# A change to a kernel

A Trainium2 kernel in Tile. Each change is traced through the code before it is run; then its result is given, and at the end why.

## The inputs

From the reference program:

~~~python
kernel_name = 'mk_adaln_d1_jaxref_r4_ba4b26'
_drawn_inputs = setup_inputs
def setup_inputs(seed: int=0):
    np.random.seed(seed)
    _w = jnp.asarray
    def _L0_attn_setup():
        import jax, jax.numpy as jnp
        import numpy as np
        NUM_HEADS = 16
        key = jax.random.key(seed)
        k1, k2, k3, k4 = jax.random.split(key, 4)
        B, N, D = (4, 512, 256)
        inputs = jax.random.normal(k1, (B, N, D), dtype=jnp.float32)
        w_in = jax.random.normal(k2, (3 * D, D), dtype=jnp.float32) * D ** (-0.5)
        w_out = jax.random.normal(k3, (D, D), dtype=jnp.float32) * D ** (-0.5)
        b_out = jax.random.normal(k4, (D,), dtype=jnp.float32) * 0.02
        return {'inputs': inputs, 'w_in': w_in, 'w_out': w_out, 'b_out': b_out}
    _L0_attn_in = _L0_attn_setup()
    def _L0_ffn_setup():
        import jax, jax.numpy as jnp
        import numpy as np
        DIM = 256
        def _reference_tuple_inner(x, W_r, W_k, W_v, mu_r, mu_k):
            B, T, C = x.shape
            x_prev = jnp.concatenate([jnp.zeros((B, 1, C), x.dtype), x[:, :-1, :]], axis=1)
            xr = mu_r * x + (1.0 - mu_r) * x_prev
            xk = mu_k * x + (1.0 - mu_k) * x_prev
            r = jax.nn.sigmoid(jnp.einsum('btc,dc->btd', xr, W_r))
            k = jnp.einsum('btc,dc->btd', xk, W_k)
            k_act = jnp.square(jax.nn.relu(k))
            out = r * jnp.einsum('btc,dc->btd', k_act, W_v)
            new_state = x[:, -1, :]
            return (out, new_state)
        key = jax.random.key(seed)
        ks = jax.random.split(key, 6)
        B, T, C = (8, 512, DIM)
        x = jax.random.normal(ks[0], (B, T, C), dtype=jnp.float32)
        s = 1.0 / np.sqrt(C)
        W_r = jax.random.uniform(ks[1], (C, C), jnp.float32, -s, s)
        W_k = jax.random.uniform(ks[2], (C, C), jnp.float32, -s, s)
        W_v = jax.random.uniform(ks[3], (C, C), jnp.float32, -s, s)
        mu_r = jax.random.uniform(ks[4], (C,), jnp.float32)
        mu_k = jax.random.uniform(ks[5], (C,), jnp.float32)
        return {'x': x, 'W_r': W_r, 'W_k': W_k, 'W_v': W_v, 'mu_r': mu_r, 'mu_k': mu_k}
    _L0_ffn_in = _L0_ffn_setup()
    _L0_c = _w((lambda *s: np.random.randn(*s).astype(np.float32) * 0.05)(8, 256))
    _L0_wmod = _w((lambda *s: np.random.randn(*s).astype(np.float32) * 0.05)(256, 6 * 256) * 256 ** (-0.5))
    _d = {'L0_attn_inputs': _L0_attn_in['inputs'], 'L0_attn_w_in': _L0_attn_in['w_in'], 'L0_attn_w_out': _L0_attn_in['w_out'], 'L0_attn_b_out': _L0_attn_in['b_out'], 'L0_ffn_W_r': _L0_ffn_in['W_r'], 'L0_ffn_W_k': _L0_ffn_in['W_k'], 'L0_ffn_W_v': _L0_ffn_in['W_v'], 'L0_ffn_mu_r': _L0_ffn_in['mu_r'], 'L0_ffn_mu_k': _L0_ffn_in['mu_k'], 'L0_c': _L0_c, 'L0_wmod': _L0_wmod}
    _x0 = _d['L0_attn_inputs']
    _d['L0_attn_inputs'] = jax.random.normal(jax.random.fold_in(jax.random.key(seed), 1), (8, 1024, 256), dtype=_x0.dtype)
    del _x0
    return _d
def setup_inputs(seed=0):
    import zlib
    import numpy as np
    out = dict(_drawn_inputs(seed))
    spreads = {}
    factors = {'L0_attn_b_out': 25.454,
     'L0_ffn_W_r': 8.0,
     'L0_ffn_W_k': 3.02,
     'L0_ffn_W_v': 2.769,
     'L0_ffn_mu_r': 8.0,
     'L0_ffn_mu_k': 5.006}
    for name, (base, spread) in spreads.items():
        noise = np.random.default_rng([zlib.crc32(name.encode()), seed]).standard_normal(out[name].shape)
        drawn = base * np.exp(spread * noise) if base else spread * noise
        out[name] = jnp.asarray(drawn.astype(out[name].dtype))
    for name, factor in factors.items():
        out[name] = (out[name] * factor).astype(out[name].dtype)
    return out
~~~

## The kernel

This version passes the check below. Lines that stand in the diff are not repeated here, as marked.

~~~python
from contextlib import ExitStack
import concourse.bass as bass
import concourse.tile as tile
from concourse import mybir
from concourse.masks import make_identity
from concourse._compat import with_exitstack
F32 = mybir.dt.float32
AF = mybir.ActivationFunctionType
ALU = mybir.AluOpType
AX = mybir.AxisListType
PSUM = bass.MemoryType.PSUM
P = 128
B, N, D = 8, 1024, 256
H, HD = 16, 16
DC = D // P
CW = 512
NC = N // CW
NT = CW // P
HG = 4
NG = H // HG
ST = 32
SP = 8
EPS = 1e-5
SCALE = HD**-0.5
MASKED = -1e30
VW = H * (HD + 1) + ST - HD - 1
KEPT = 6
DIAGONAL = [(0,), (1,), (2, 3)]
STEPS = (
    [(0, i, True) for i in DIAGONAL]
    + [(1, (i,), False) for i in range(NT)]
    + [(1, i, True) for i in DIAGONAL]
)
FIRST, WHOLE, LAST = range(3), range(3, 7), range(7, 10)
LAG = len(STEPS)
GROUP_ENDS = {2: (0, 1, 2), 4: (3, 4), 6: (5, 6), 9: (7, 8, 9)}
@with_exitstack
def adaln_block(
    ctx: ExitStack,
    tc: tile.TileContext,
    x: bass.AP,
    wqk: bass.AP,
    wv: bass.AP,
    wo: bass.AP,
    b_out: bass.AP,
    w_r: bass.AP,
    w_k: bass.AP,
    w_v: bass.AP,
    mu_r: bass.AP,
    mu_k: bass.AP,
    cT: bass.AP,
    wmod: bass.AP,
    out: bass.AP,
):
    nc = tc.nc
    const = ctx.enter_context(tc.tile_pool(name="const", bufs=1))
    sb = ctx.enter_context(tc.tile_pool(name="sb", bufs=1))
    dram = ctx.enter_context(tc.tile_pool(name="dram", bufs=1, space=bass.MemoryType.DRAM))
    ps_t = ctx.enter_context(tc.tile_pool(name="ps_t", bufs=4, space=PSUM))
# ... lines 60 to 80 stand in the diff
    def tokens(ap, b, c):
# ... lines 82 to 99 stand in the diff
    for c in range(DC):
# ... lines 101 to 118 stand in the diff
    wo_sb = load(wo, D, "wo_sb")
    wr_sb = load(w_r, D, "wr_sb")
    wk_sb = load(w_k, D, "wk_sb")
# ... lines 122 to 189 stand in the diff
                start=(c == 0),
                stop=(c == DC - 1),
# ... lines 192 to 211 stand in the diff
        def __call__(self):
            self.f()
    def both(*fs):
        def f():
            for g in fs:
                g()
        return f
    def halves(f):
        return [Item(lambda: f(0)), Item(lambda: f(1))]
    def statistics(xt, S, tag, half):
        if half == 0:
            S["st"] = sb.tile([P, NT, 6], F32, tag="st", bufs=2, name=f"st{tag}")
            S["mv"] = sb.tile([P, NT, 2], F32, tag="mv", bufs=2, name=f"mv{tag}")
# ... lines 225 to 240 stand in the diff
                S["rs"][:, t : t + 1],
                ALU.subtract,
                ALU.mult,
            )
# ... lines 245 to 254 stand in the diff
            bias=modT[:, shift, d, b : b + 1],
            scale=modT[:, scale, d, b : b + 1],
        )
# ... lines 258 to 264 stand in the diff
                    start=(d == 0),
                    stop=(d == DC - 1),
                )
    def prep(b, c):
        S = A[b, c]
        def stats(half):
            statistics(S["xa"], S, f"a{b}_{c}", half)
        def norm(half):
            normalise(S["xa"], S, f"a{b}_{c}", half)
            if half == 0:
# ... lines 275 to 281 stand in the diff
            transposed(S["h"], S["hT"][:, d, :], b, d, SHIFT_A, SCALE_A, f"pta{b}_{c}_{d}")
        def qk(n, half):
# ... lines 284 to 290 stand in the diff
                    start=(d == 0),
                    stop=(d == DC - 1),
# ... lines 293 to 321 stand in the diff
                pv.rearrange("p (t h e) -> p t h e", t=2, e=HD),
            )
        return [
            *halves(stats),
            *halves(norm),
            Item(both(lambda: turn(0), lambda: turn(1)), 1),
            Item(both(lambda: qk(0, 0), lambda: qk(1, 0)), 1),
            Item(both(lambda: v(0), lambda: v(2)), 1),
            Item(both(lambda: qk(0, 1), lambda: qk(1, 1)), 1),
        ]
    def maxima(u, k, half):
        c, tiles, diagonal = STEPS[k]
        V = U[u]
        q, kk = q_of[u % KEPT], k_of[u % KEPT]
        if ("max", c) not in V:
            V["max", c] = sb.tile(
                [P, c + 1, HG * NT], F32, tag=f"max{c}", bufs=2, name=f"max{u}_{c}"
            )
        mx = V["max", c][:, 0 if diagonal else 1]
        js = (2 * half, 2 * half + 1)
        pp = ps_s.tile([P, 2, CW], F32, tag="s", name=f"pp{u}_{k}_{half}")
        parts, at = [], 0
        for i in tiles:
            t = NT - 1 - i if diagonal else i
            n = (t + 1) * P if diagonal else CW
            parts.append((t, slice(at, at + n)))
            at += n
        def products(m):
            if m >= len(parts):
                return
            t, cols = parts[m]
            q0 = c * CW + t * P
# ... lines 354 to 360 stand in the diff
                    start=True,
                    stop=True,
                )
        def largest():
            if diagonal:
# ... lines 366 to 391 stand in the diff
        for i in tiles:
            lo = i * P if diagonal else 0
            parts.append((c * NT + i if diagonal else i, lo, slice(at, at + CW - lo)))
            at += CW - lo
        return parts, at
    def weights(u, k, half):
        c, _, diagonal = STEPS[k]
        V = U[u]
        q, kk = q_of[u % KEPT], k_of[u % KEPT]
        js = (2 * half, 2 * half + 1)
        pw = [ps_t.tile([P, CW], F32, tag="t", name=f"pw{u}_{k}_{j}") for j in js]
        parts, total = parts_of(k)
        def products(m):
            if m >= len(parts):
                return
# ... lines 407 to 413 stand in the diff
                    start=True,
                    stop=True,
                )
# ... lines 417 to 427 stand in the diff
                    compare_op=ALU.is_ge,
                    fill=0.0,
                    base=0,
                    channel_multiplier=-1,
                )
            V["w", k, half] = w
        return products, exponentials
    def attend(u, k):
        c = STEPS[k][0]
        V = U[u]
        b, g = divmod(u, NG)
        po = bank(f"po{u}_{k}")
        parts = [(at, *part) for at in GROUP_ENDS[k] for part in parts_of(at)[0]]
# ... lines 441 to 447 stand in the diff
                    start=m == 0,
                    stop=m == len(parts) - 1,
# ... lines 450 to 458 stand in the diff
        S = A[b, c]
# ... lines 460 to 508 stand in the diff
            normalise(S["x"], S, f"b{b}_{c}", half)
        def turn(d):
# ... lines 511 to 534 stand in the diff
                    S["h2T"][:, d, :CW],
                    ALU.mult,
                    ALU.add,
                )
        def receptance(t0):
# ... lines 540 to 551 stand in the diff
                    start=(d == 0),
                    stop=(d == DC - 1),
                )
# ... lines 555 to 570 stand in the diff
            Item(bias),
            Item(both(lambda: project(0), lambda: project(2)), 1),
            *halves(stats),
            *halves(norm),
            Item(lambda: turn(0), 1),
            Item(lambda: turn(1), 1),
            Item(mix),
            Item(lambda: mixed(0)),
            Item(lambda: mixed(1)),
            Item(both(lambda: receptance(0), lambda: receptance(2)), 1),
            Item(both(lambda: key(0), lambda: key(1)), 1),
            Item(both(lambda: value(0), lambda: value(2)), 1),
        ]
# ... lines 584 to 589 stand in the diff
                parts.append((half, weights(*T, half)))
            if S:
                parts.append((half, maxima(*S, half if alone else 1 - half)))
        for half in range(1 if alone else 2):
            some = [p for at, p in parts if alone or at == half]
            for m in range(2):
                for products, _ in some:
                    products(m)
            for _, after in some:
                after()
        while soon and soon[0][0] <= now:
            soon.pop(0)[1]()
        for f in fill:
            f()
        if T1 and T1[1] in GROUP_ENDS:
            finish(T1, now)
        if S:
# ... lines 607 to 613 stand in the diff
        attend(u, k)
        c = STEPS[k][0]
        if k == ends[u, c][-1]:
# ... lines 617 to 625 stand in the diff
        done = [0] * len(lists)
        for at, slot in enumerate(slots):
            taken = (at - 1) % len(STEPS) in GROUP_ENDS
            lag = [len(a) * (at + 1) / n - d for (a, n), d in zip(lists, done)]
            for n in sorted(range(len(lists)), key=lambda n: -lag[n]):
                items, over = lists[n]
                if done[n] == len(items) or lag[n] <= -1:
                    continue
                f, late = items[done[n]], lag[n] > 2.5 or at >= over - 1
                if f.pe and taken and not late:
                    continue
                if not f.pe and lag[n] <= 0:
                    continue
                taken = taken or f.pe
                slot.append(f)
                done[n] += 1
        for (items, _), d in zip(lists, done):
            slots[-1] += items[d:]
        return slots
    n_fill = NG * len(STEPS)
    units = [(u, k) for u in range(B * NG) for k in range(len(STEPS))]
    order_s, order_t = list(units), list(units)
    y, z = B * NG - 2, B * NG - 1
    order_s[-2 * LAG :] = [
        *[(y, k) for k in (*FIRST, *WHOLE)],
        *[(z, k) for k in FIRST],
        *[(y, k) for k in LAST],
        *[(z, k) for k in (*LAST, *WHOLE)],
    ]
    order_t[-2 * LAG :] = [
        *[(y, k) for k in FIRST],
        *[(z, k) for k in FIRST],
        *[(y, k) for k in (*WHOLE, *LAST)],
        *[(z, k) for k in (*WHOLE, *LAST)],
    ]
    ends = {}
    for u, k in order_t:
        ends.setdefault((u, STEPS[k][0]), []).append(k)
    slots = [[] for _ in range(len(units) + LAG)]
    def fill(items, first, last):
# ... lines 666 to 675 stand in the diff
        before = []
        if b < B - 1:
            two = prep(b + 1, 0), prep(b + 1, 1)
            before = [*two[0][:-1], *two[1][:-1], two[0][-1], two[1][-1]]
        if b < B - 1:
            some = spread([(after, n_fill - 1), (before, n_fill - LAG - 1)])
            for n, fs in enumerate(some):
                slots[at + n] += fs
        else:
# ... lines 685 to 692 stand in the diff
        compare_op=ALU.is_ge,
        fill=MASKED,
# ... lines 695 to 703 stand in the diff
        f()
    modulation(0)
# ... lines 706 to 716 stand in the diff
            order_t[now - LAG - 1] if now > LAG else None,
            order_s[now] if now < len(order_s) else None,
            now,
            f,
# ... lines 721 to 726 stand in the diff
def kernel(
    L0_attn_inputs,
    L0_attn_w_in,
    L0_attn_w_out,
    L0_attn_b_out,
    L0_ffn_W_r,
    L0_ffn_W_k,
    L0_ffn_W_v,
    L0_ffn_mu_r,
    L0_ffn_mu_k,
    L0_c,
    L0_wmod,
):
    import numpy as np
    import concourse.bacc as bacc
    from concourse.bass_utils import run_bass_kernel_spmd
    w_in = np.asarray(L0_attn_w_in)
    qk = np.zeros((2, H, ST, D), w_in.dtype)
    qk[:, :, :HD] = w_in[: 2 * D].reshape(2, H, HD, D)
    given = {
        "x": L0_attn_inputs,
        "wqk": qk.reshape(2 * H * ST, D).T,
        "wv": w_in[2 * D :].T,
        "wo": np.asarray(L0_attn_w_out).T,
        "b_out": L0_attn_b_out,
        "w_r": np.asarray(L0_ffn_W_r).T,
        "w_k": np.asarray(L0_ffn_W_k).T,
        "w_v": np.asarray(L0_ffn_W_v).T,
        "mu_r": L0_ffn_mu_r,
        "mu_k": L0_ffn_mu_k,
        "cT": np.asarray(L0_c).T,
        "wmod": L0_wmod,
    }
    nc = bacc.Bacc("TRN2", target_bir_lowering=False, num_devices=1)
    arrays, args = {}, []
    for name, a in given.items():
        a = np.ascontiguousarray(a)
        arrays[f"in_{name}"] = a
        args.append(
            nc.dram_tensor(
                f"in_{name}", a.shape, mybir.dt.from_np(a.dtype), kind="ExternalInput"
            ).ap()
        )
    args.append(nc.dram_tensor("out_0", (B, N, D), F32, kind="ExternalOutput").ap())
    with tile.TileContext(nc) as tc:
        adaln_block(tc, *args)
    r = run_bass_kernel_spmd(nc, [arrays], core_ids=[0])
    return r.results[0]["out_0"]
~~~

## The check

Each version is built for the chip and then run in the instruction-level simulator with its race detector on. The run must end, and the outputs must be finite and agree with the reference within bounds. A version can fail by a data race, a semaphore race, a deadlock, NaN or inf, wrong values, a read of memory that it has not written, or a refusal by the build. The simulator fills memory that was never written with NaN and refuses most reads of bytes that still belong to an earlier tile. Tile gives a tile its slot at its first write; tiles of one tag take their slots in the order in which the code first writes them, while other ready work may be reordered; a deadlock over slots is found when the kernel is built.

## Change 1, to the kernel above

~~~diff
--- before.py
+++ after.py
@@ -60,21 +60,38 @@
     ps_s = ctx.enter_context(tc.tile_pool(name="ps_s", bufs=2, space=PSUM))
     def bank(name):
         return ps_t.tile([P, CW], F32, tag="t", name=name)
-    issued = []
-    def in_order(f):
-        def g(*args, **kwargs):
-            i = f(*args, **kwargs).ins
-            if issued:
-                tc.add_manual_dep(
-                    i,
-                    issued[-1].name,
-                    mybir.DependencyInfo(
-                        mybir.DependencyClass.NoSync, mybir.DependencyReason.DATA
-                    ),
-                    reason="in order",
-                )
-            issued[:] = [i]
-        return g
+    issued = {}
+    strict = [False]
+    class InOrder:
+        def __init__(self, engine, always=False):
+            self.engine, self.always = engine, always
+        def __getattr__(self, name):
+            f = getattr(self.engine, name)
+            def g(*args, **kwargs):
+                made = f(*args, **kwargs)
+                if self.always or strict[0]:
+                    before = issued.get(id(self))
+                    if before:
+                        tc.add_manual_dep(
+                            made.ins,
+                            before.name,
+                            mybir.DependencyInfo(
+                                mybir.DependencyClass.NoSync, mybir.DependencyReason.DATA
+                            ),
+                            reason="in order",
+                        )
+                    issued[id(self)] = made.ins
+                return made
+            return g
+    pe, dve, act = InOrder(nc.tensor, True), InOrder(nc.vector), InOrder(nc.scalar)
+    pool, sync = InOrder(nc.gpsimd), InOrder(nc.sync)
+    clock = [-1]
+    due = []
+    def later(f):
+        if strict[0]:
+            due.append((clock[0] + 1, f))
+        else:
+            f()
     A = {(b, c): {} for b in range(B) for c in range(NC)}
     G = [dict() for _ in range(B)]
     U = [dict() for _ in range(B * NG)]
@@ -82,18 +99,18 @@
         return ap[b, c * CW : (c + 1) * CW, :].rearrange("(t p) d -> p t d", p=P)
     def load_xa(b, c):
         A[b, c]["xa"] = sb.tile([P, NT, D], F32, tag="xa", name=f"xa{b}_{c}")
-        nc.sync.dma_start(A[b, c]["xa"], tokens(x, b, c))
+        sync.dma_start(A[b, c]["xa"], tokens(x, b, c))
     load_xa(0, 0)
     def load(ap, cols, name):
         t = const.tile([P, DC, cols], F32, tag=name, name=name)
-        nc.sync.dma_start(t, ap.rearrange("(c p) e -> p c e", p=P))
+        sync.dma_start(t, ap.rearrange("(c p) e -> p c e", p=P))
         return t
     scT = load(cT, B, "scT")
     wm = []
     for n, k in enumerate((0, 1, 3, 4)):
         wm.append(sb.tile([P, DC, D], F32, tag="w", bufs=8, name=f"wm{n}"))
         if n < 2:
-            nc.sync.dma_start(
+            sync.dma_start(
                 wm[n], wmod[:, k * D : (k + 1) * D].rearrange("(c p) e -> p c e", p=P)
             )
     padded = []
@@ -101,18 +118,18 @@
         padded.append(
             sb.tile([P, 2 * H, ST], F32, tag=("step", "mix")[c], name=f"padded{c}")
         )
-        nc.sync.dma_start(
+        sync.dma_start(
             padded[c], wqk[c * P : (c + 1) * P, :].rearrange("p (h e) -> p h e", e=ST)
         )
     for n, k in ((2, 3), (3, 4)):
-        nc.sync.dma_start(
+        sync.dma_start(
             wm[n], wmod[:, k * D : (k + 1) * D].rearrange("(c p) e -> p c e", p=P)
         )
     wqk_sb = const.tile([P, DC, 2 * D], F32, tag="wqk_sb", name="wqk_sb")
     wv_sb = load(wv, D, "wv_sb")
     wgate = const.tile([P, DC, 2, D], F32, tag="wgate", name="wgate")
     for n, k in enumerate((2, 5)):
-        nc.sync.dma_start(
+        sync.dma_start(
             wgate[:, :, n, :],
             wmod[:, k * D : (k + 1) * D].rearrange("(c p) e -> p c e", p=P),
         )
@@ -122,68 +139,77 @@
     wfv_sb = load(w_v, D, "wfv_sb")
     mus = const.tile([P, 2, DC], F32, tag="mus", name="mus")
     for n, mu in enumerate((mu_r, mu_k)):
-        nc.sync.dma_start(mus[:, n, :], mu.rearrange("(c p) -> p c", p=P))
+        sync.dma_start(mus[:, n, :], mu.rearrange("(c p) -> p c", p=P))
     b_bc = const.tile([P, D], F32, tag="b_bc", name="b_bc")
-    nc.sync.dma_start(b_bc, b_out.partition_broadcast(P))
+    sync.dma_start(b_bc, b_out.partition_broadcast(P))
     ident = const.tile([P, P], F32, tag="ident", name="ident")
     make_identity(nc, ident)
     m_half = const.tile([P, NT], F32, tag="m_half", name="m_half")
-    nc.gpsimd.memset(m_half, -0.5)
+    pool.memset(m_half, -0.5)
     q_of, k_of = [], []
     for u in range(KEPT):
         q_of.append(const.tile([P, N], F32, tag=f"q{u}", name=f"q{u}"))
         k_of.append(const.tile([P, N], F32, tag=f"k{u}", name=f"k{u}"))
     zero = const.tile([P, 1], F32, tag="zero", name="zero")
     one = const.tile([P, 1], F32, tag="one", name="one")
-    nc.gpsimd.memset(zero, 0.0)
-    nc.gpsimd.memset(one, 1.0)
+    pool.memset(zero, 0.0)
+    pool.memset(one, 1.0)
     def clear_strips(u, engine=None):
         if engine is None:
-            nc.scalar.copy(q_of[u], zero.to_broadcast([P, N]))
-            nc.scalar.copy(k_of[u], one.to_broadcast([P, N]))
+            act.copy(q_of[u], zero.to_broadcast([P, N]))
+            act.copy(k_of[u], one.to_broadcast([P, N]))
         else:
             engine.memset(q_of[u], 0.0)
             engine.memset(k_of[u], 1.0)
-    zeros = const.tile([HG, P], F32, tag="zeros", name="zeros")
     v_of = []
     for n in range(2 * NC):
         v_of.append(const.tile([P, NT, VW], F32, tag=f"v{n}", name=f"v{n}"))
+    padded_of = [
+        [dram.tile([2 * HG, ST, CW], F32, tag=f"pad{n}{m}", name=f"pad{n}{m}") for m in range(2)]
+        for n in range(2)
+    ]
+    def clear_dram():
+        for n, of in enumerate((q_of[2], k_of[2])):
+            for m in range(2):
+                sync.dma_start(padded_of[n][m][:, HD:, :], of[:, :CW])
     def clear_v(n):
         to = v_of[n].rearrange("p t e -> p (t e)")
-        nc.scalar.copy(to, one.to_broadcast([P, NT * VW]))
+        act.copy(to, one.to_broadcast([P, NT * VW]))
+    def strips(t):
+        return t.rearrange("(j s) n -> j s n", s=ST)
     def row_of(t):
-        return t.rearrange("(j s) n -> j s n", s=ST)[:, HD, :]
+        return strips(t)[:, HD, :]
     def v_tile(b, i):
         return v_of[(b * NC + i // NT) % (2 * NC)][:, i % NT]
     modT = const.tile([P, 4, DC, B], F32, tag="modT", name="modT")
     sg = const.tile([P, DC, B], F32, tag="sg", name="sg")
-    nc.scalar.activation(sg, scT, AF.Tanh, scale=0.5)
-    nc.vector.tensor_scalar(sg, sg, 1.0, 0.5, ALU.add, ALU.mult)
-    nc.vector.tensor_mul(scT, scT, sg)
+    act.activation(sg, scT, AF.Tanh, scale=0.5)
+    dve.tensor_scalar(sg, sg, 1.0, 0.5, ALU.add, ALU.mult)
+    dve.tensor_mul(scT, scT, sg)
     def modulation(n0):
         pm = bank(f"pm{n0}")
         for n in (n0, n0 + 1):
             for f in range(DC):
                 at = ((n - n0) * DC + f) * B
                 for c in range(DC):
-                    in_order(nc.tensor.matmul)(
+                    pe.matmul(
                         pm[:, at : at + B],
                         wm[n][:, c, f * P : (f + 1) * P],
                         scT[:, c, :],
                         start=(c == 0),
                         stop=(c == DC - 1),
                     )
-        nc.vector.tensor_copy(
+        dve.tensor_copy(
             modT[:, n0 : n0 + 2].rearrange("p k f b -> p (k f b)"), pm[:, : 2 * DC * B]
         )
-        nc.vector.tensor_scalar_add(modT[:, n0 + 1], modT[:, n0 + 1], 1.0)
+        dve.tensor_scalar_add(modT[:, n0 + 1], modT[:, n0 + 1], 1.0)
     SHIFT_A, SCALE_A, SHIFT_B, SCALE_B = range(4)
     def gates(b):
         scb = sb.tile([P, DC, P], F32, tag="over", bufs=2, name=f"scb{b}")
-        nc.gpsimd.tensor_copy(scb, scT[:, :, b : b + 1].to_broadcast([P, DC, P]))
+        pool.tensor_copy(scb, scT[:, :, b : b + 1].to_broadcast([P, DC, P]))
         pg = bank(f"pg{b}")
         for c in range(DC):
-            in_order(nc.tensor.matmul)(
+            pe.matmul(
                 pg,
                 scb[:, c, :],
                 wgate[:, c].rearrange("p n e -> p (n e)"),
@@ -192,20 +218,20 @@
             )
         both = sb.tile([P, 2, 2 * D], F32, tag="h", bufs=2, name=f"gates{b}")
         sign, gate = both[:, 0, :], both[:, 1, :]
-        nc.vector.tensor_scalar(sign, pg, 0.0, 2.0, ALU.is_ge, ALU.mult)
-        nc.scalar.activation(gate, pg, AF.Abs)
-        nc.gpsimd.tensor_scalar_max(gate, gate, 0.25)
-        nc.vector.scalar_tensor_tensor(gate, sign, -1.0, gate, ALU.add, ALU.mult)
-        nc.vector.tensor_scalar_mul(gate[:, D:], gate[:, D:], 0.5)
+        dve.tensor_scalar(sign, pg, 0.0, 2.0, ALU.is_ge, ALU.mult)
+        act.activation(gate, pg, AF.Abs)
+        pool.tensor_scalar_max(gate, gate, 0.25)
+        dve.scalar_tensor_tensor(gate, sign, -1.0, gate, ALU.add, ALU.mult)
+        dve.tensor_scalar_mul(gate[:, D:], gate[:, D:], 0.5)
         G[b]["wo"] = sb.tile([P, DC, D], F32, tag="wob", bufs=2, name=f"wob{b}")
         G[b]["wv"] = sb.tile([P, DC, D], F32, tag="wvb", bufs=2, name=f"wvb{b}")
         G[b]["bias"] = sb.tile([P, D], F32, tag="biasb", bufs=2, name=f"biasb{b}")
         for n, (to, of) in enumerate(((G[b]["wo"], wo_sb), (G[b]["wv"], wfv_sb))):
             for c in range(DC):
-                nc.gpsimd.tensor_mul(
+                pool.tensor_mul(
                     to[:, c, :], of[:, c, :], gate[:, n * D : (n + 1) * D]
                 )
-        nc.gpsimd.tensor_mul(G[b]["bias"], b_bc, gate[:, :D])
+        pool.tensor_mul(G[b]["bias"], b_bc, gate[:, :D])
     class Item:
         def __init__(self, f, pe=0):
             self.f, self.pe = f, pe
@@ -225,16 +251,16 @@
             S["rs"] = sb.tile([P, NT], F32, tag="rs", bufs=2, name=f"rs{tag}")
         st, mv, rs = S["st"], S["mv"], S["rs"]
         for t in (2 * half, 2 * half + 1):
-            nc.vector.bn_stats(st[:, t, :], xt[:, t, :])
-            nc.vector.bn_aggr(mv[:, t, :], st[:, t, :])
+            dve.bn_stats(st[:, t, :], xt[:, t, :])
+            dve.bn_aggr(mv[:, t, :], st[:, t, :])
         if half:
-            nc.vector.tensor_scalar_add(rs, mv[:, :, 1], EPS)
-            nc.gpsimd.tensor_tensor(rs, rs, m_half, ALU.pow)
+            dve.tensor_scalar_add(rs, mv[:, :, 1], EPS)
+            pool.tensor_tensor(rs, rs, m_half, ALU.pow)
     def normalise(xt, S, tag, half):
         if half == 0:
             S["h"] = sb.tile([P, NT, D], F32, tag="h", bufs=2, name=f"h{tag}")
         for t in (2 * half, 2 * half + 1):
-            nc.vector.tensor_scalar(
+            dve.tensor_scalar(
                 S["h"][:, t, :],
                 xt[:, t, :],
                 S["mv"][:, t, 0:1],
@@ -245,10 +271,10 @@
     def transposed(h, to, b, d, shift, scale, name):
         pt = bank(name)
         for t in range(NT):
-            in_order(nc.tensor.transpose)(
+            pe.transpose(
                 pt[:, t * P : (t + 1) * P], h[:, t, d * P : (d + 1) * P], ident
             )
-        nc.scalar.activation(
+        act.activation(
             to,
             pt,
             AF.Identity,
@@ -258,7 +284,7 @@
     def rows(to, lhs, rhs, ts):
         for n, t in enumerate(ts):
             for d in range(DC):
-                in_order(nc.tensor.matmul)(
+                pe.matmul(
                     to[:, n * D : (n + 1) * D],
                     lhs[:, d, t * P : (t + 1) * P],
                     rhs[:, d, :],
@@ -275,7 +301,7 @@
                 return
             nxt = b * NC + c + 1
             if nxt < B * NC:
-                load_xa(nxt // NC, nxt % NC)
+                later(lambda: load_xa(nxt // NC, nxt % NC))
         def turn(d):
             if d == 0:
                 S["hT"] = sb.tile([P, DC, CW], F32, tag="hT", bufs=2, name=f"hT{b}_{c}")
@@ -284,7 +310,7 @@
             pq = bank(f"pq{b}_{c}_{n}_{half}")
             at = n * D + half * P
             for d in range(DC):
-                in_order(nc.tensor.matmul)(
+                pe.matmul(
                     pq,
                     wqk_sb[:, d, at : at + P],
                     S["hT"][:, d, :],
@@ -293,29 +319,38 @@
                 )
             w = sb.tile([P, CW], F32, tag="qk", bufs=2, name=f"qk{b}_{c}_{n}_{half}")
             if n == 0:
-                nc.scalar.mul(w, pq, SCALE)
+                act.mul(w, pq, SCALE)
             else:
-                nc.scalar.copy(w, pq)
-            for g2 in range(2):
-                to = (q_of, k_of)[n][(b * NG + 2 * half + g2) % KEPT]
-                queue = nc.scalar if n and b == 0 else nc.sync
-                if n == 0 and b * NG + 2 * half + g2 >= KEPT:
-                    nc.sync.dma_start(
-                        row_of(to)[:, c * CW : (c + 1) * CW].rearrange(
-                            "j (t q) -> j t q", q=P
-                        ),
-                        zeros.unsqueeze(1).to_broadcast([HG, NT, P]),
-                    )
-                for j in range(HG):
-                    queue.dma_start(
-                        to[j * ST : j * ST + HD, c * CW : (c + 1) * CW],
-                        w[(g2 * HG + j) * HD : (g2 * HG + j + 1) * HD, :],
-                    )
+                act.copy(w, pq)
+            def to_strips():
+                queue = act if n else sync
+                for g2 in range(2):
+                    to = (q_of, k_of)[n][(b * NG + 2 * half + g2) % KEPT]
+                    for j in range(HG):
+                        queue.dma_start(
+                            to[j * ST : j * ST + HD, c * CW : (c + 1) * CW],
+                            w[(g2 * HG + j) * HD : (g2 * HG + j + 1) * HD, :],
+                        )
+            def by_dram():
+                scratch = padded_of[n][half]
+                sync.dma_start(scratch[:, :HD, :], w)
+                def read():
+                    for g2 in range(2):
+                        to = (q_of, k_of)[n][(b * NG + 2 * half + g2) % KEPT]
+                        sync.dma_start(
+                            to[:, c * CW : (c + 1) * CW],
+                            scratch[g2 * HG : (g2 + 1) * HG].rearrange("h s n -> (h s) n"),
+                        )
+                later(read)
+            if strict[0]:
+                later(by_dram)
+            else:
+                to_strips()
         def v(t0):
             pv = bank(f"pv{b}_{c}_{t0}")
             rows(pv, S["hT"], wv_sb, (t0, t0 + 1))
             to = v_of[(b * NC + c) % (2 * NC)]
-            nc.scalar.copy(
+            act.copy(
                 to[:, t0 : t0 + 2, : H * (HD + 1)].rearrange(
                     "p t (h e) -> p t h e", e=HD + 1
                 )[:, :, :, :HD],
@@ -354,7 +389,7 @@
             k0 = c * CW if diagonal else 0
             for n2, j in enumerate(js):
                 rs = slice(j * ST, (j + 1) * ST)
-                in_order(nc.tensor.matmul)(
+                pe.matmul(
                     pp[:, n2, cols],
                     q[rs, q0 : q0 + P],
                     kk[rs, k0 : k0 + cols.stop - cols.start],
@@ -366,26 +401,31 @@
                 blocks = len(parts)
                 lo = parts[0][1].stop - P
                 on = pp[:, :, lo : lo + blocks * P].rearrange("p h (m q) -> p h m q", q=P)
-                nc.vector.tensor_add(
+                dve.tensor_add(
                     on, on, mask.unsqueeze(1).unsqueeze(1).to_broadcast([P, 2, blocks, P])
                 )
             for t, cols in parts:
                 to = mx[:, t * HG + js[0] : t * HG + js[0] + 2]
-                nc.vector.tensor_reduce(to, pp[:, :, cols], AX.X, ALU.max)
+                dve.tensor_reduce(to, pp[:, :, cols], AX.X, ALU.max)
         return products, largest
+    def join(u, c):
+        V = U[u]
+        if c:
+            mx = V["max", c]
+            dve.tensor_max(mx[:, 0], mx[:, 0], mx[:, 1])
     def subtract(u, c):
         V = U[u]
         mx = V["max", c]
-        if c:
-            nc.vector.tensor_max(mx[:, 0], mx[:, 0], mx[:, 1])
         pt = bank(f"pmx{u}_{c}")
         for t in range(NT):
-            in_order(nc.tensor.transpose)(
+            pe.transpose(
                 pt[:HG, t * P : (t + 1) * P], mx[:, 0, t * HG : (t + 1) * HG], ident
             )
         row = sb.tile([HG, CW], F32, tag="mrow", name=f"mrow{u}_{c}")
-        nc.scalar.mul(row, pt[:HG, :], -1.0)
-        nc.sync.dma_start(row_of(q_of[u % KEPT])[:, c * CW : (c + 1) * CW], row)
+        act.mul(row, pt[:HG, :], -1.0)
+        later(
+            lambda: sync.dma_start(row_of(q_of[u % KEPT])[:, c * CW : (c + 1) * CW], row)
+        )
     def parts_of(k):
         c, tiles, diagonal = STEPS[k]
         parts, at = [], 0
@@ -407,7 +447,7 @@
             kt, lo, cols = parts[m]
             for n2, j in enumerate(js):
                 rs = slice(j * ST, (j + 1) * ST)
-                in_order(nc.tensor.matmul)(
+                pe.matmul(
                     pw[n2][:, cols],
                     kk[rs, kt * P : (kt + 1) * P],
                     q[rs, c * CW + lo : (c + 1) * CW],
@@ -417,11 +457,11 @@
         def exponentials():
             w = sb.tile([P, 2, CW], F32, tag="w", bufs=8, name=f"w{u}_{k}_{half}")
             for n2 in range(2):
-                nc.scalar.activation(w[:, n2, :total], pw[n2][:, :total], AF.Exp)
+                act.activation(w[:, n2, :total], pw[n2][:, :total], AF.Exp)
             if diagonal:
                 blocks = len(parts)
                 on = w.rearrange("p h (m q) -> p h m q", q=CW // 2)[:, :, :blocks, :P]
-                nc.gpsimd.affine_select(
+                pool.affine_select(
                     out=on,
                     in_=on,
                     pattern=[[0, 2], [0, blocks], [1, P]],
@@ -441,7 +481,7 @@
         ws = {(at, half): V.pop(("w", at, half)) for at in GROUP_ENDS[k] for half in range(2)}
         for m, (at, kt, lo, cols) in enumerate(parts):
             for j in range(HG):
-                in_order(nc.tensor.matmul)(
+                pe.matmul(
                     po[j * ST : (j + 1) * ST, lo:],
                     v_tile(b, kt)[:, (g * HG + j) * (HD + 1) :][:, :ST],
                     ws[at, j // 2][:, j % 2, cols],
@@ -450,9 +490,9 @@
                 )
         if ("o", c) not in V:
             V["o", c] = sb.tile([P, CW], F32, tag="o", bufs=3, name=f"o{u}_{c}")
-            nc.scalar.copy(V["o", c], po)
+            act.copy(V["o", c], po)
         else:
-            nc.vector.tensor_add(V["o", c], V["o", c], po)
+            dve.tensor_add(V["o", c], V["o", c], po)
     def gather(u, c):
         V = U[u]
         b, g = divmod(u, NG)
@@ -460,49 +500,50 @@
         if g == 0:
             S["oT"] = sb.tile([P, DC, CW], F32, tag=f"oT{c}", bufs=2, name=f"oT{b}_{c}")
         if g % 2 == 0:
-            S["sums"] = dram.tile([2 * HG, CW], F32, tag="sums", bufs=4, name=f"sums{u}_{c}")
-        nc.sync.dma_start(
-            S["sums"][(g % 2) * HG : (g % 2 + 1) * HG, :], row_of(V["o", c])
-        )
-        for j in range(HG):
-            at = (g % 2) * HG * HD + j * HD
-            nc.sync.dma_start(
-                S["oT"][at : at + HD, g // 2, :], V["o", c][j * ST : j * ST + HD, :]
-            )
+            S["od"] = dram.tile([2 * HG, ST, CW], F32, tag="od", bufs=4, name=f"od{u}_{c}")
+        od = S["od"][(g % 2) * HG : (g % 2 + 1) * HG]
+        sync.dma_start(od.rearrange("h s n -> (h s) n"), V["o", c])
+        at = (g % 2) * HG * HD
+        later(
+            lambda: sync.dma_start(S["oT"][at : at + HG * HD, g // 2, :], od[:, :HD, :])
+        )
     def spread_sums(b, c, d):
         S = A[b, c]
         S["few", d] = sb.tile([2 * HG * SP, CW // SP], F32, tag="few", bufs=2, name=f"few{b}_{c}_{d}")
-        nc.sync.dma_start(S["few", d], S["sums"].rearrange("h (s q) -> (h s) q", s=SP))
+        sync.dma_start(S["few", d], S["od"][:, HD, :].rearrange("h (s q) -> h s q", s=SP))
     def invert(b, c, d):
+        few = A[b, c]["few", d]
+        dve.reciprocal(few, few)
+    def write_over(b, c, d):
         S = A[b, c]
-        few = S["few", d]
-        nc.vector.reciprocal(few, few)
         over = dram.tile([2 * HG, CW], F32, tag="over", bufs=4, name=f"over{b}_{c}_{d}")
-        nc.sync.dma_start(over.rearrange("h (s q) -> (h s) q", s=SP), few)
+        sync.dma_start(over.rearrange("h (s q) -> (h s) q", s=SP), S["few", d])
+        S["overs", d] = over
+    def read_over(b, c, d):
+        S = A[b, c]
         S["over", d] = sb.tile([P, CW], F32, tag="over", bufs=2, name=f"ov{b}_{c}_{d}")
-        for h in range(2 * HG):
-            nc.sync.dma_start(
-                S["over", d][h * HD : (h + 1) * HD, :],
-                over[h, :].partition_broadcast(HD),
-            )
+        sync.dma_start(
+            S["over", d],
+            S["overs", d].unsqueeze(1).to_broadcast([2 * HG, HD, CW]),
+        )
     def divide(b, c, d):
         S = A[b, c]
-        nc.gpsimd.tensor_mul(S["oT"][:, d, :], S["oT"][:, d, :], S["over", d])
+        pool.tensor_mul(S["oT"][:, d, :], S["oT"][:, d, :], S["over", d])
     def post(b, c):
         S = A[b, c]
         before = {}
         def load_xb():
             S["x"] = sb.tile([P, NT, D], F32, tag="xb", bufs=2, name=f"xb{b}_{c}")
-            nc.sync.dma_start(S["x"], tokens(x, b, c))
+            sync.dma_start(S["x"], tokens(x, b, c))
         def bias():
             for t in range(NT):
-                nc.gpsimd.tensor_add(S["x"][:, t, :], S["x"][:, t, :], G[b]["bias"])
+                pool.tensor_add(S["x"][:, t, :], S["x"][:, t, :], G[b]["bias"])
         def flat(t0):
             return S["x"][:, t0 : t0 + 2, :].rearrange("p t e -> p (t e)")
         def project(t0):
             py = bank(f"py{b}_{c}_{t0}")
             rows(py, S["oT"], G[b]["wo"], (t0, t0 + 1))
-            nc.vector.tensor_add(flat(t0), flat(t0), py)
+            dve.tensor_add(flat(t0), flat(t0), py)
         def stats(half):
             statistics(S["x"], S, f"b{b}_{c}", half)
         def norm(half):
@@ -511,24 +552,24 @@
             if d == 0:
                 S["h2T"] = sb.tile([P, DC, CW + 1], F32, tag="h2T", name=f"h2T{b}_{c}")
                 if c == 0:
-                    nc.gpsimd.memset(S["h2T"][:, :, 0:1], 0.0)
+                    pool.memset(S["h2T"][:, :, 0:1], 0.0)
                 else:
-                    nc.gpsimd.tensor_copy(S["h2T"][:, :, 0:1], A[b, 0]["edge"])
+                    pool.tensor_copy(S["h2T"][:, :, 0:1], A[b, 0]["edge"])
             to = S["h2T"][:, d, 1:]
             transposed(S["h"], to, b, d, SHIFT_B, SCALE_B, f"ptb{b}_{c}_{d}")
         def mix():
             if c == 0:
                 S["edge"] = sb.tile([P, DC, 1], F32, tag="edge", name=f"edge{b}")
-                nc.gpsimd.tensor_copy(S["edge"], S["h2T"][:, :, CW:])
+                pool.tensor_copy(S["edge"], S["h2T"][:, :, CW:])
             S["step"] = sb.tile([P, DC, CW], F32, tag="step", name=f"step{b}_{c}")
             S["mix"] = sb.tile([P, DC, CW], F32, tag="mix", name=f"mix{b}_{c}")
             for d in range(DC):
-                nc.gpsimd.tensor_sub(
+                pool.tensor_sub(
                     S["step"][:, d, :], S["h2T"][:, d, 1:], S["h2T"][:, d, :CW]
                 )
         def mixed(n):
             for d in range(DC):
-                nc.vector.scalar_tensor_tensor(
+                dve.scalar_tensor_tensor(
                     (S["mix"], S["step"])[n][:, d, :],
                     S["step"][:, d, :],
                     mus[:, n, d : d + 1],
@@ -540,12 +581,12 @@
             pr = bank(f"pr{b}_{c}_{t0}")
             rows(pr, S["mix"], wr_sb, (t0, t0 + 1))
             r = sb.tile([P, CW], F32, tag="r", bufs=2, name=f"r{b}_{c}_{t0}")
-            nc.scalar.activation(r, pr, AF.Tanh, scale=0.5)
+            act.activation(r, pr, AF.Tanh, scale=0.5)
             S["r", t0] = r
         def key(e):
             pk = bank(f"pk{b}_{c}_{e}")
             for d in range(DC):
-                in_order(nc.tensor.matmul)(
+                pe.matmul(
                     pk,
                     wk_sb[:, d, e * P : (e + 1) * P],
                     S["step"][:, d, :],
@@ -555,16 +596,16 @@
             if e == 0:
                 S["ka"] = sb.tile([P, DC, CW], F32, tag="mix", name=f"ka{b}_{c}")
             ka = S["ka"][:, e, :]
-            nc.scalar.activation(ka, pk, AF.Relu)
-            nc.gpsimd.tensor_mul(ka, ka, ka)
+            act.activation(ka, pk, AF.Relu)
+            pool.tensor_mul(ka, ka, ka)
         def value(t0):
             pv = bank(f"pkv{b}_{c}_{t0}")
             rows(pv, S["ka"], G[b]["wv"], (t0, t0 + 1))
             r = S["r", t0]
-            nc.vector.scalar_tensor_tensor(r, r, 1.0, pv, ALU.add, ALU.mult)
-            nc.gpsimd.tensor_add(flat(t0), flat(t0), r)
+            dve.scalar_tensor_tensor(r, r, 1.0, pv, ALU.add, ALU.mult)
+            pool.tensor_add(flat(t0), flat(t0), r)
             if t0:
-                nc.sync.dma_start(tokens(out, b, c), S["x"])
+                later(lambda: sync.dma_start(tokens(out, b, c), S["x"]))
         return [
             Item(load_xb),
             *([Item(lambda: gates(b), 1)] if c == 0 else []),
@@ -584,6 +625,10 @@
     soon = []
     def step(T, T1, S, now, fill):
         alone = not (T and S)
+        clock[0] = now
+        for f in [f for at, f in due if at <= now]:
+            f()
+        due[:] = [d for d in due if d[0] > now]
         parts = []
         for half in range(2):
             if T:
@@ -607,7 +652,8 @@
             u, c = S[0], STEPS[S[1]][0]
             left[u, c] = left.get((u, c), sum(c == other for other, _, _ in STEPS)) - 1
             if left[u, c] == 0:
-                soon.append((now + 2, lambda: subtract(u, c)))
+                join(u, c)
+                soon.append((now + 1, lambda: subtract(u, c)))
         soon.sort(key=lambda z: z[0])
     def finish(T, now):
         u, k = T
@@ -617,9 +663,9 @@
             soon.append((now + 1, lambda: gather(u, c)))
             b, g = divmod(u, NG)
             if g % 2:
-                soon.append((now + 2, lambda: spread_sums(b, c, g // 2)))
-                soon.append((now + 3, lambda: invert(b, c, g // 2)))
-                soon.append((now + 5, lambda: divide(b, c, g // 2)))
+                for n, f in enumerate((spread_sums, invert, write_over, read_over)):
+                    soon.append((now + 2 + n, lambda f=f: f(b, c, g // 2)))
+                soon.append((now + 7, lambda: divide(b, c, g // 2)))
     left = {}
     def spread(lists):
         slots = [[] for _ in range(n_fill)]
@@ -666,10 +712,8 @@
         for n, f in enumerate(items):
             slots[first + n * (last - first) // len(items)].append(f)
     first, second = prep(0, 0), prep(0, 1)
-    fill([lambda: clear_strips(2), lambda: clear_strips(3)], 0, 1)
     fill([*first[6:], *second[6:], lambda: modulation(2)], 0, LAG)
-    fill([lambda u=u: clear_strips(u) for u in range(NG, KEPT)], 2, 6)
-    fill([lambda: clear_v(2), lambda: clear_v(3)], 6, LAG)
+    fill([lambda: clear_v(2), lambda: clear_v(3)], 2, LAG)
     for b in range(B):
         at = LAG + b * n_fill
         after = post(b - 1, 0) + post(b - 1, 1) if b else []
@@ -685,8 +729,8 @@
             fill(after, at, at + n_fill - LAG + 2)
             fill(post(b, 0), at + n_fill - LAG + 3, at + n_fill)
     mask = const.tile([P, P], F32, tag="mask", name="mask")
-    nc.gpsimd.memset(mask, 0.0)
-    nc.gpsimd.affine_select(
+    pool.memset(mask, 0.0)
+    pool.affine_select(
         out=mask,
         in_=mask,
         pattern=[[-1, P]],
@@ -695,9 +739,10 @@
         base=0,
         channel_multiplier=1,
     )
-    nc.gpsimd.memset(zeros, 0.0)
-    clear_strips(0, nc.vector)
-    clear_strips(1, nc.gpsimd)
+    clear_strips(0, dve)
+    clear_strips(1, pool)
+    clear_strips(2)
+    clear_dram()
     for n in range(2):
         clear_v(n)
     for f in first[:2]:
@@ -706,11 +751,12 @@
     for f in first[2:4]:
         f()
     for c in range(DC):
-        nc.scalar.copy(
+        act.copy(
             wqk_sb[:, c, :].rearrange("p (h e) -> p h e", e=HD), padded[c][:, :, :HD]
         )
     for f in first[4:6] + second[:6]:
         f()
+    strict[0] = True
     for now, f in enumerate(slots):
         step(
             order_t[now - LAG] if now >= LAG else None,
@@ -721,6 +767,9 @@
         )
     finish(order_t[-1], len(slots))
     for _, f in soon:
+        f()
+    strict[0] = False
+    for _, f in due:
         f()
     for f in post(B - 1, 1):
         f()
~~~

### Trace

1. Hunks in order.
- `InOrder`: NoSync order edges per engine, always on `pe`, elsewhere once `strict[0]` is set; `later` defers a call one step through `due`.
- Loads, constants, modulation, gates, statistics, transposes, rows: renames.
- `zeros` removed; DRAM `padded_of[n][m]` [8, 32, 512], tags `pad00..pad11`; `clear_dram`; `strips`.
- `load_xa` deferred.
- `qk`: `to_strips` (not strict) or `by_dram` plus `read` (strict); the zeroing DMA of row HD is removed.
- `join` split from `subtract`, which moves to now+1; the `mrow` DMA is deferred.
- `gather`: DRAM `od` [8, 32, 512], bufs 4; one deferred DMA into `oT`.
- `spread_sums` reads `S["od"]`; `invert`, `write_over`, `read_over` at now+3..5; `divide` at now+7.
- Output store deferred; `step` drains `due`.
- Clears: strips 3 to 5 lose theirs, `clear_strips(2)` and `clear_dram` go to the prologue, `clear_v(2/3)` earlier; tail drains `due`.

2. Who writes `q_of[3..5]`, `k_of[3..5]`? The prologue runs `first[4:6] + second[:6]`: `qk(0,0)`, `qk(1,0)` for c=0,1, not strict, into strips 0 and 1, both cleared. `qk(n,1)` of b=0 is `first[7]` and `second[7]`. The fill list has 5 items, slot n*10//5: slots 2 and 6. Strict, so `by_dram` at 3 and 7, `read` at 4 and 8. `read` writes `to[:, c*CW:(c+1)*CW]` over all 128 partitions from 4×32 scratch rows. Unit 2 is first read at now=20 (c=0) and 23 (c=1). Strips 4 and 5 get b=1 half 0 the same way. Every byte is written before its read.

3. Scratch rows 16 to 31. `sync.dma_start(padded_of[n][m][:, HD:, :], of[:, :CW])` moves 8×16×512 = 65,536 elements from 128×512 = 65,536. The source is constant (0 for q, 1 for k), written by `clear_strips(2)` just before. Later stores touch only `scratch[:, :HD, :]`, so each `read` resets q's row 16 to 0 and k's to 1. That replaces the removed zeroing. `w` row h·16+s maps to scratch[h, s], as in the old per-strip copies. The first `read` into strip 2 must follow `clear_dram`'s read of it, a WAR Tile tracks. The two sides have different dim splits, [8,16,512] against [128,512]; the Trainium skill, DMA: Bandwidth & Descriptors, picks the engine count from both outer dims, here 8, and notes DMAs with differently split sides completing. No SBUF side steps partitions in a later dim.

4. Scratch reuse. Each item holds `qk(0,h)` and `qk(1,h)`, different n. For the same [n][half], c=0 at slot s stores at s+1 and reads at s+2. If c=1 falls at s+1, `due` holds by_dram(c1) and read(c0) both at s+2. read(c0) is appended at the start of step s+1, before that step's fill appends by_dram(c1), so the read comes first. A same-slot pair would overwrite. In `spread`, `taken = taken or f.pe` and one item per list per slot prevent it; only the leftover `slots[-1] += items[d:]` could pair them. `before` has 20 items over 29 slots, 8 of them pe; from `at >= over - 1` items are always late, with 11 more slots. No leftover pair. Tag `qk`, bufs 2: two tiles per item, both stored at the start of the next step, before the next `act.mul`. No slot cycle.

5. Does the two-step delay pass the first reader or hit an old unit? Fill region b starts at 10+40b. Batch b+1 half 1 is units 4b+6, 4b+7, whose strips held units 4b and 4b+1. Their last T step is 10(4b+1)+9+10 = 40b+29, relative slot 19. These items are the last two of 20, near relative 27 and 28, so the read lands later. The first reader is at 40b+60, relative 50. Half 0 is units 4b+4, 4b+5; unit 4b+4 starts S at 40b+40, relative 30, and reads c=1 from relative 33. Item 7 (`qk` c=0, index 7) and index 16 sit near slots 11 and 24, plus 2: in time. Their old units 4b−2, 4b−1 end T at relative −1.

6. The max row. For unit u, c=0 ends S at 10u+2; `join`, then `subtract` at 10u+3, DMA at the start of 10u+4; T begins at 10u+10. c=1 ends at 10u+9, subtract 10u+10, DMA 10u+11, T c=1 at 10u+13. Tail, with base 300: y c=0 ends at index 2, T at S index 10. z FIRST ends at 9, DMA at 11, T at 13. y LAST ends at 12, DMA at 14, T y WHOLE at 16. z ends at 19, DMA at 21, T z WHOLE at 23. All precede their reader. `mrow` has one slot; subtracts are at least 3 steps apart and the DMA follows after one.

7. `finish` timing, finish at F. `gather` at F+1, `oT` DMA at the start of F+2. `spread_sums` at F+2 reads `S["od"]` from A[b,c]; the next even g replaces it many steps later, and the lambda binds the local `od`. `V["o", c]` is fully written, since `po` gets 4×32 rows. Row 16 gives the sums, [8,8,64] into `few` [64,64]. `od[:, :HD, :]` is [4,16,512] into 64 partitions at 0 or 64. `read_over` repeats its DRAM source; the same page allows a repeating source. `divide` at F+7 follows both.

8. Does `project` now precede `divide`? Unit 4b+3 has its last T at 40b+49, finish at 40b+50, exactly slot 0 of the next region; divide for c=1 at relative 7. c=0 finishes at relative −7, divide at relative 0. `after` has 29 items over 39 slots: `project` of c=0 is index 3, slot 3 or later; that of c=1 is index 17, near slot 23. Last batch: z c=0 T ends at index 5, now=10+300+5=315, finish 316, divide 323. `post(7,0)` fills from at+33 = 290+33 = 323 to 330, with 15 items; `project` is index 3, slot 323+21//15 = 324. `soon` also runs before fill. c=1: the tail runs `finish`, then `soon` in sorted order, then `due`.

9. Correction to step 8's tail: `divide` runs in `soon` while strict is still set, and `gather` there defers its `oT` DMA through `later`. Order: `finish(order_t[-1])` appends gather(z,1), spread_sums, invert, write_over, read_over, divide. The loop runs them all. gather(z=31, g=3) appends the DMA for `oT[64:128, 1, :]` to `due`. `divide(7,1,1)` then runs `pool.tensor_mul(S["oT"][:, 1, :], ...)` before `for _, f in due: f()`. The tile `oT7_1` was allocated at g=0; partitions 64 to 127 of d=1 have not been written under this name. With bufs 2, that slot last held `oT5_1`. The multiply reads bytes of an earlier tile. The DMA, ordered after by WAW, then overwrites them with undivided values.

10. Tag `over` (SBUF, bufs 2) is shared by `scb` and `ov`. `ov` lives from F+5 to F+7 and its readers follow in program order; with strict order on each engine matching trace order, a cycle needs a third tile written before the first's reader is traced. `ov` tiles are at least 3 steps apart, with one `scb` per batch consumed within its item. No cycle. Engine and memory choices are unchanged by the renames.

11. Weighing. Steps 2 to 8 and 10 close. Step 9 is certain on every schedule: the last `divide` is traced before the DMA that fills half its operand. The simulator should refuse the read of bytes belonging to the earlier `oT1` tile; wrong values would follow only if the read were let through. A build refusal of the unevenly split DMAs remains a smaller risk. Forecast: a stale read in the tail.

Verdict before the run: it reads memory that it has not written, or goes out of bounds (chance of passing: 4 in 100).

### Result

The version read memory that it had not written, or went out of bounds.

~~~text
RuntimeError: Attempt to read data for sbuf tensor oT7_1_13257 (id: 1221) accessed memory that's potentially conflicting with
  - oT5_1_9718 (line 501, id: 903)
~~~

## Trying a fix

Step 9 found it: `oT7_1_13257` is the operand of `divide(7, 1, 1)`, and `oT5_1_9718` is the slot's earlier tile. The tail's `gather` must issue its `oT` DMA before `divide`, so `strict[0] = False` belongs before the `soon` loop, where `later` then calls at once.

~~~diff
--- before.py
+++ after.py
@@ -767,7 +767,7 @@
         )
     finish(order_t[-1], len(slots))
+    strict[0] = False
     for _, f in soon:
         f()
-    strict[0] = False
     for _, f in due:
         f()
~~~

The last `gather` now writes `oT[64:128, 1, :]` before `divide` reads it, so Tile orders the multiply after the DMA. The tail's instructions lose their strict engine edges, but data dependencies and slot waits remain. The only call likely left in `due` is the output store of `post(7, 0)`, which needs none of the tail's results. No tile or space is added. The remaining risk is a wrong value or race that the refusal hid. Chance of passing: 88 in 100.

The patched version passed the check.

The pass confirms that the order in the tail was the fault; the patched version was not run on a chip. The patch cures it: the last `gather` DMA is now traced ahead of `divide`. It gives up the one-step deferral and the strict order edges outside `pe` for the six calls left in `soon`; the main loop keeps both. The printed code shows no second place to mend.

## Why change 1 failed

The rule comes from the tool: Tile orders a read only after writes that were traced before it, so a call left in `due` cannot hold back a reader already traced. In the kernel before the change, `gather` issued its DMAs at once, ahead of `divide`. A chip would be harmed (not run): the late DMA overwrites those partitions with undivided values, which `project` then uses.

The trace in hindsight. The forecast was right. Step 9 decided it, correcting step 8's unjudged remark on the tail. Step 8's "c=0 finishes at relative −7" and its finish at 316 hold. Several counts are false. `prep` returns 8 items, so `before` holds 16, not the 20 of steps 4 and 5, and its half-0 `qk` items are indices 5 and 12, not 7 and 16. `post` returns 16 items for c=0 and 15 for c=1, so in step 8 `after` holds 31, not 29, `project` of c=1 is index 18, not 17, and `post(7,0)` has 16 items, not 15; its `project` still falls in slot 323+21//16 = 324. Step 3 also misreads its page: where that page names DMAs whose two sides are split differently, it lists them among the cases over the descriptor limit that timed out. None of these touches the fault, and the patched version keeps those lines. Slot positions in steps 5 and 8 ("near relative 27 and 28") were estimates of `spread`, not run by hand, and step 4's "No leftover pair" rested on the same estimate. The patched version keeps the unevenly split DMAs and passed, so the doubt in step 11 about a build refusal is settled.

To carry over. When a change defers writes into a queue that the main loop drains each step, check the code after the loop separately: each deferred write must be traced before its reader, even where the tail runs pending calls without advancing the step.
